# A change to a kernel

A Trainium2 kernel in raw Bass. Each change is traced through the code before it is run; then its result is given, and at the end why.

## The inputs

From the reference program:

~~~python
kernel_name = 'mk_adaln_ffn_d4_seqx_r8_621cd3'
~~~

The reference program's inputs, by name, type and shape:

~~~text
x: float32 [4, 256, 256]
fside_BxSxS_0: float32 [4, 256, 256]
cond_512: float32 [4, 64]
L0_cond_w: float32 [256]
L0_cond_u: float32 [256]
L0_ffn_gate_weight: float32 [128, 256]
L0_ffn_gate_up_proj: float32 [48, 192, 256]
L0_ffn_down_proj: float32 [48, 256, 96]
L0_ffn_old_to_new: int32 [128]
L1_cond_w: float32 [256]
L1_cond_u: float32 [256]
L1_ffn_router_w: float32 [8, 256]
L1_ffn_wg: float32 [8, 256, 176]
L1_ffn_wu: float32 [8, 256, 176]
L1_ffn_wd: float32 [8, 176, 256]
L1_ffn_sg: float32 [256, 352]
L1_ffn_su: float32 [256, 352]
L1_ffn_sd: float32 [352, 256]
L2_cond_w: float32 [256]
L2_cond_u: float32 [256]
L2_ffn_gate_w: float32 [14, 256]
L2_ffn_cls_w: float32 [14, 256]
L2_ffn_extra_scale: float32 [14]
L2_ffn_extra_bias: float32 [14]
L2_ffn_wg: float32 [14, 176, 256]
L2_ffn_wu: float32 [14, 176, 256]
L2_ffn_wd: float32 [14, 256, 176]
L2_ffn_sg: float32 [352, 256]
L2_ffn_su: float32 [352, 256]
L2_ffn_sd: float32 [256, 352]
L3_cond_w: float32 [256]
L3_cond_u: float32 [256]
L3_ffn_gate_weight: float32 [16, 256]
L3_ffn_fc_up_blocks_scale: float32 [16, 16, 128]
L3_ffn_fc_up_global_scale: float32 [1]
L3_ffn_fc_down_blocks_scale: float32 [16, 8, 256]
L3_ffn_fc_down_global_scale: float32 [1]
L3_ffn_fc_up_qweights: int32 [16, 256, 128]
L3_ffn_fc_down_qweights: int32 [16, 128, 256]
~~~

## The kernel

This version passes the check below. Parts that the changes do not touch are left out, as marked.

~~~python
from contextlib import ExitStack
import concourse.bass as bass
from concourse import mybir
P = 128
NB, NT, C = 4, 256, 256
TOK = NB * NT
KT = C // P
HALF = TOK // 2
TT = TOK // P
NL = 4
TD = 64
UNITS = KT * NB
WKV_IN = [(UNITS, 2 * UNITS), (0, 0), (3 * UNITS, UNITS), (0, 0)]
HB = 4
E0, KEPT, TOP0, CAP, I0 = 128, 48, 8, 96, 96
E1, I1, SH1 = 8, 176, 352
E2, I2, SH2 = 14, 176, 352
E3, I3, GROUP = 16, 128, 16
EPS = 1e-20
CH = [KEPT * I0 // P, -(-(E1 * I1 + SH1) // P), (E2 * I2 + SH2) // P, E3]
C0 = [sum(CH[:l]) for l in range(NL)]
S0 = [2 * c for c in C0]
GLU = C0[3]
KG = [2 * KEPT, 2 * (E1 + 1), 2 * (E2 + 1), 2 * E3]
UPC = 2 * KT * P
DN0 = UPC + P
WC = DN0 + C
GW = [E0, E1, 2 * E2, E3]
G0 = [sum(GW[:l]) for l in range(NL)]
NG = P // GROUP
QLOADS = 2 + KT + 1
assert all(c % 2 == 0 for c in CH)
F32, F32R, BF16, I32, U32 = (mybir.dt.float32, mybir.dt.float32r, mybir.dt.bfloat16,
                             mybir.dt.int32, mybir.dt.uint32)
ALU = mybir.AluOpType
ACT = mybir.ActivationFunctionType
AX = mybir.AxisListType.X
# ... lines 38 to 60 stand in the diff
        def sb(name, shape, dt=F32):
            return ctx.enter_context(nc.sbuf_tensor(name, shape, dt))
        def sem(name):
            return ctx.enter_context(nc.semaphore(name))
        x = sb("x", [P, KT, TOK])
        cnd = sb("cnd", [P, KT, TOK])
        c_hi = sb("c_hi", [P, KT, TOK], F32R)
        c_lo = sb("c_lo", [P, KT, TOK], F32R)
        R = sb("R", [P, NL * UNITS, NT])
        fs = sb("fs", [P, UNITS, NT])
# ... lines 71 to 81 left out
        wus = sb("wus", [P, NL, 2, KT])
# ... lines 83 to 89 left out
        w_hi = sb("w_hi", [P, 2, WC], F32R)
        w_lo = sb("w_lo", [P, 2, WC], F32R)
        act_g = sb("act_g", [P, 2, HALF])
        t = sb("t", [P, 2, HALF])
        h = sb("h", [P, 2, HALF])
        h_hi = sb("h_hi", [P, HB, HALF], F32R)
        h_lo = sb("h_lo", [P, HB, HALF], F32R)
        gws = sb("gws", [P, KT, sum(GW)])
        gates = sb("gates", [P, TOK], F32R)
        lg = sb("lg", [P, TT, E0])
        ex = sb("ex", [P, TT, E0])
# ... lines 101 to 107 stand in the diff
        r8 = sb("r8", [P, 4, TT])
        rcs = sb("rcs", [P, 2, E2])
        gsc = sb("gsc", [P, 2])
        keep_i = sb("keep_i", [P, E0], I32)
        keep = sb("keep", [P, 2, E0])
        o2n_ci = sb("o2n_ci", [P, 1], I32)
        o2n_c = sb("o2n_c", [P, 1])
        remap = sb("remap", [P, 2, 2 * KEPT], F32R)
        ident_s = sb("ident_s", [P, P])
        tri_s = sb("tri_s", [P, P])
        tri16 = sb("tri16", [P, P], BF16)
        ones16 = sb("ones16", [P, P], BF16)
        iota_s = sb("iota_s", [P, E0])
        y_ps = ctx.enter_context(nc.psum_tensor("y_ps", [P, KT, 2, HALF], F32))
        g_ps = ctx.enter_context(nc.psum_tensor("g_ps", [P, 2, HALF], F32))
        u_ps = ctx.enter_context(nc.psum_tensor("u_ps", [P, HALF], F32))
        r_ps = ctx.enter_context(nc.psum_tensor("r_ps", [P, 512], F32))
        in_x, in_fs, in_te, in_wu = sem("in_x"), sem("in_fs"), sem("in_te"), sem("in_wu")
        in_gw, in_rc = sem("in_gw"), sem("in_rc")
        raw_in = [sem("raw_in0"), sem("raw_in1")]
        q_in = [sem("q_in0"), sem("q_in1")]
        up_hi_ready, up_lo_ready, w_deq = sem("up_hi_ready"), sem("up_lo_ready"), sem("w_deq")
        down_hi_ready, down_lo_ready = sem("down_hi_ready"), sem("down_lo_ready")
        w_deq_part, sum_ready = sem("w_deq_part"), sem("sum_ready")
        g_ready, u_ready, gate_ready = sem("g_ready"), sem("u_ready"), sem("gate_ready")
        act_ready, t_ready, h_ready = sem("act_ready"), sem("t_ready"), sem("h_ready")
        h_hi_ready, h_lo_ready, y_done = sem("h_hi_ready"), sem("h_lo_ready"), sem("y_done")
        x_ready, sig_ready, c_ready = sem("x_ready"), sem("sig_ready"), sem("c_ready")
# ... lines 136 to 142 stand in the diff
        dif_ready, scan_ready, num_ready, R_ready = (sem("dif_ready"), sem("scan_ready"),
                                                     sem("num_ready"), sem("R_ready"))
        out_done = sem("out_done")
        block = ctx.enter_context(nc.Block())
# ... lines 147 to 152 stand in the diff
        def _(sp):
            def load_glu(c, slot):
                wait(sp, down_lo_ready, c - 1)
                sp.dma_start(raw[:, slot, :], wglu[bass.ds(c, 1)].rearrange("a p n -> p (a n)")
# ... lines 157 to 161 left out
            sp.dma_start(wus[:, :, :, :].rearrange("p a b c -> p (a b c)"), wu).then_inc(in_wu, 16)
# ... lines 163 to 175 left out
            def load_q(e, slot):
# ... lines 177 to 179 left out
                for k in range(KT + 1):
# ... lines 181 to 183 left out
                    src = src.rearrange("a g n -> (a g) n").unsqueeze(1).to_broadcast([NG, GROUP, n])
# ... lines 185 to 194 left out
            for n, (hf, m) in enumerate(BLOCKS):
                sp.wait_ge(x_ready, (NL - 1) * len(BLOCKS) + n + 1)
                sp.dma_start(out[m, :, hf * HALF:(hf + 1) * HALF], blk(x, hf, m)).then_inc(out_done, 16)
            sp.wait_ge(out_done, 16 * len(BLOCKS))
        @block.tensor
        def _(pe):
            def split_mm(dst, w_at, rhs_hi, rhs_lo, start, stop):
                n = 0
                for slot, cols, k in w_at:
                    for w, r in ((w_hi, rhs_hi), (w_hi, rhs_lo), (w_lo, rhs_hi)):
                        n += 1
                        mm = pe.matmul(dst, w[:, slot, cols], r(k), start=start and n == 1,
# ... lines 207 to 213 stand in the diff
                def hi(kt):
                    return c_hi[:, kt, tok]
                def lo(kt):
# ... lines 217 to 223 stand in the diff
                elif k < 2:
                    pe.wait_ge(h_ready, S0[3])
                else:
                    pe.wait_ge(act_ready, gs - 1)
                split_mm(g_ps[:, par, :], [(slot, col(j), j) for j in range(KT)], hi, lo,
                         True, True).then_inc(g_ready, 1)
                if layer < 3:
                    wait(pe, t_ready, gs)
# ... lines 232 to 249 stand in the diff
                for m in range(KT):
                    mm = split_mm(y_ps[:, m, hf, :], [(slot, slice(DN0 + m * P, DN0 + (m + 1) * P), 0)],
# ... lines 252 to 334 stand in the diff
                if glu:
                    act.wait_ge(raw_in[slot], (c - slot) * 8 + 16)
                    act.activation(w_hi[:, slot, 0:DN0], raw[:, slot, 0:DN0], ACT.Copy
                                   ).then_inc(up_hi_ready, 1)
                else:
                    act.wait_ge(w_deq, c - GLU + 1)
                    act.activation(w_hi[:, slot, 0:C], raw[:, slot, 0:C], ACT.Copy)
                    act.activation(w_hi[0:KG[3], slot, UPC:DN0], raw_sel[:, slot, :], ACT.Copy
                                   ).then_inc(up_hi_ready, 1)
# ... lines 344 to 392 stand in the diff
            act.activation(wexp[:, :, :], wexp[:, :, :], ACT.Exp, scale=-1.0).then_inc(wexp_ready, 1)
            act.wait_ge(kexp_ready, 1)
            act.activation(ek[:, :, :], ek[:, :, :], ACT.Exp).then_inc(kexp_ready, 1)
# ... lines 396 to 428 stand in the diff
            def link(ins):
                count[0] += 1
                ins.then_inc(dve_done, 1)
                dve.wait_ge(dve_done, count[0])
            def scans(q, src_q, buf):
                dec = decay[:, bass.ds(q, 1)].to_broadcast([P, NT])
                for n, (src, rev) in enumerate(((ekv, ekv_rev), (ek, ek_rev))):
                    dve.tensor_tensor_scan(fwd[:, buf, n, :], dec, unit(src, src_q), 0.0, ALU.mult, ALU.add)
                    last = dve.tensor_tensor_scan(bwd[:, buf, n, ::-1], dec, unit(rev, src_q), 0.0,
# ... lines 438 to 445 left out
            def ratio(q, buf):
                dve.wait_ge(R_ready, q * 3 + 2)
                dve.scalar_tensor_tensor(out=unit(R, q), in0=fwd[:, buf, 0, :],
                                         scalar=oscale[:, bass.ds(q, 1)], in1=fwd[:, buf, 1, :],
                                         op0=ALU.mult, op1=ALU.mult).then_inc(R_ready, 1)
                dve.wait_ge(R_ready, q * 3 + 3)
            dve.wait_ge(in_te, 16)
            dve.tensor_reduce(tfs[:, :], te[:, :, :], AX, ALU.add).then_inc(tf_ready, 1)
            dve.wait_ge(in_fs, 16)
            dve.tensor_scalar(ek[:, :, :], fs[:, :, :], 30.0, None, ALU.min).then_inc(kexp_ready, 1)
# ... lines 456 to 464 stand in the diff
            dve.tensor_copy(tri16[:, :], tri_s[:, :])
            dve.memset(ones16[:, :], 1.0)
            dve.tensor_copy(o2n_c[:, :], o2n_ci[:, :])
            link(dve.tensor_copy(keep[:, 0, :], keep_i[:, :]))
# ... lines 469 to 482 left out
            dve.tensor_tensor(decay[:, :].rearrange("p (a b) -> p a b", b=NB),
                              tdec[:, :].unsqueeze(1).to_broadcast(shape),
                              wexp[:, :, :].rearrange("p l k -> p (l k)").unsqueeze(2).to_broadcast(shape),
                              ALU.mult)
# ... lines 487 to 494 stand in the diff
                    ratio(i * 2 + r, r)
            scans(UNITS - 1, UNITS - 1, 1)
# ... lines 497 to 516 stand in the diff
                    ins = dve.max(v8[:, i, :], src[:, i, 0:n])
                link(ins)
                for i in range(TT):
                    ins = dve.max_index(i8[:, i, :], v8[:, i, :], src[:, i, 0:n])
# ... lines 521 to 528 left out
            def parts(g, n, one):
                if one:
                    link(dve.memset(g[:, :, n:n + 1], 1.0))
                    n += 1
                link(dve.tensor_copy(gcat[:, :, 0:n], g[:, :, 0:n]))
                dve.tensor_tensor(gcat[:, :, n:2 * n], g[:, :, 0:n], gcat[:, :, 0:n].bitcast(F32),
                                  ALU.subtract).then_inc(gcat_ready, 1)
# ... lines 536 to 578 stand in the diff
                    link(dve.reciprocal(r8[:, 3, :], r8[:, 1, :]))
                    link(dve.tensor_tensor(ex[:, :, 0:n], ex[:, :, 0:n], spread(r8[:, 3, :], n), ALU.mult))
                    link(dve.tensor_tensor(lg[:, :, 0:n], ex[:, :, 0:n],
                                           rcs[:, 1:2, :].to_broadcast([P, TT, n]), ALU.add))
                    top2(lg, n)
                    link(dve.tensor_tensor(ex[:, :, 0:n], ex[:, :, 0:n],
# ... lines 585 to 601 stand in the diff
                                              in1=r8[:, 2, :], op0=ALU.mult, op1=ALU.add))
                link(dve.reciprocal(r8[:, 3, :], r8[:, 2, :]))
                link(dve.tensor_tensor(ex[:, :, 0:n], ex[:, :, 0:n], spread(r8[:, 3, :], n), ALU.mult))
                parts(ex, n, layer == 1)
            def dequantize(e, slot):
                dve.wait_ge(q_in[slot], (e - slot) * (8 * QLOADS) + 16 * QLOADS)
                dve.wait_ge(down_lo_ready, e + (GLU - 1))
                up, dn = raw[:, slot, 0:C], raw[:, slot, DN0:WC]
                dve.scalar_tensor_tensor(out=up, in0=raw_q[:, slot, 0:C], scalar=-8.0,
                                         in1=raw_s[:, slot, 0:C], op0=ALU.add, op1=ALU.mult)
                dve.scalar_tensor_tensor(out=dn, in0=raw_q[:, slot, C:2 * C], scalar=-8.0,
                                         in1=raw_s[:, slot, C:2 * C], op0=ALU.add, op1=ALU.mult
                                         ).then_inc(w_deq_part, 1)
                dve.wait_ge(w_deq_part, e * 2 + 1)
                dve.tensor_scalar(up, up, gsc[:, 0:1], None, ALU.mult).then_inc(w_deq_part, 1)
                dve.tensor_scalar(dn, dn, gsc[:, 1:2], None, ALU.mult).then_inc(w_deq, 1)
            def weights_lo(slot, cols, hi_sem, lo_sem, c):
                dve.wait_ge(hi_sem, c + 1)
                dve.tensor_tensor(w_lo[:, slot, cols], raw[:, slot, cols],
                                  w_hi[:, slot, cols].bitcast(F32), ALU.subtract).then_inc(lo_sem, 1)
            def wkv(q, k):
                if k == 0:
                    scans(q, q % UNITS, 0)
                if k == 2:
# ... lines 626 to 667 stand in the diff
                return pool.tensor_tensor(dst, src, hi.bitcast(F32), ALU.subtract)
            def wkv_dif(q, src_q, buf):
                e, dv, d = unit(R, q), dif[:, buf, 0, :], dif[:, buf, 1, :]
                pool.tensor_tensor(d, e, unit(ek, src_q), ALU.subtract).then_inc(dif_ready, 1)
                pool.wait_ge(dif_ready, q * 2 + 1)
                pool.tensor_tensor(dv, d, unit(fs, src_q), ALU.mult).then_inc(dif_ready, 1)
# ... lines 674 to 701 left out
                def body(gs, c, k):
                    pool.wait_ge(h_hi_ready, gs + 1)
                    lo_part(h_lo[:, k % HB, :], h[:, k % 2, :], h_hi[:, k % HB, :]).then_inc(h_lo_ready, 1)
# ... lines 705 to 723 left out
    return sels, sel3, np.eye(P, dtype=np.float32), tri, iota
# ... lines 725 to 727 left out
    gate, up = (np.pad(a, ((0, 0), (0, pad))) for a in (gate, up))
    down = np.pad(down, ((0, pad), (0, 0)))
# ... lines 730 to 780 left out
~~~

## The check

Each version is built for the chip and then run in the instruction-level simulator with its race detector on. The run must end, and the outputs must be finite and agree with the reference within bounds. A version can fail by a data race, a semaphore race, a deadlock, NaN or inf, wrong values, a read of memory that it has not written, or a refusal by the build. The simulator fills memory that was never written with NaN and refuses most reads of bytes that still belong to an earlier tile.

## Change 1, to the kernel above

~~~diff
--- before.py
+++ after.py
@@ -38,23 +38,28 @@
 def wait(eng, sem, value):
     if not isinstance(value, int) or value > 0:
         eng.wait_ge(sem, value)
-def steps(eng, layer, body, behind=None):
+def place(layer, k):
+    if k < 4 or k >= 2 * CH[layer] - 4:
+        return k // 4 * 2 + k % 2, k % 4 // 2
+    return k // 2, k % 2
+def steps(eng, layer, body, behind=None, head=4):
     s0, c0, n = S0[layer], C0[layer], 2 * CH[layer]
-    for k in range(4):
-        body(s0 + k, c0 + k // 2, k)
+    for k in range(head):
+        body(s0 + k, c0 + place(layer, k)[0], k)
     q0, units = WKV_IN[layer]
-    split = 1 + (units if behind else 0)
-    if split > 1:
-        with eng.Fori(1, split) as i:
+    first, end = head // 4, n // 4 - 1
+    split = first + (units if behind else 0)
+    if split > first:
+        with eng.Fori(first, split) as i:
             for k in range(4):
-                body(i * 4 + (s0 + k), i * 2 + (c0 + k // 2), k + 4)
-                behind(i + (q0 - 1), k)
-    if split < n // 4 - 1:
-        with eng.Fori(split, n // 4 - 1) as i:
+                body(i * 4 + (s0 + k), i * 2 + (c0 + k // 2), head + k)
+                behind(i + (q0 - first), k)
+    if split < end:
+        with eng.Fori(split, end) as i:
             for k in range(4):
-                body(i * 4 + (s0 + k), i * 2 + (c0 + k // 2), k + 4)
+                body(i * 4 + (s0 + k), i * 2 + (c0 + k // 2), head + k)
     for k in range(n - 4, n):
-        body(s0 + k, c0 + k // 2, k)
+        body(s0 + k, c0 + place(layer, k)[0], k)
 def build(nc, xT, fT, cond, wu, o2n_row, o2n_col, gwT, rconst, gscale, wglu, wq, s_up, s_down, sel3,
           ident, tri, iota, out):
     with ExitStack() as ctx:
@@ -101,7 +106,7 @@
         sel = sb("sel", [P, TT, E0])
         sel16 = sb("sel16", [P, TT, E0], BF16)
         gcat = sb("gcat", [P, TT, E0], F32R)
-        gold = h_hi[:, :, :].rearrange("p (a b) n -> p a (b n)", a=2)
+        gold = h_hi[:, :, :].rearrange("p (a b) n -> p a b n", a=2)
         v8 = sb("v8", [P, TT, 8])
         i8 = sb("i8", [P, TT, 8], U32)
         if8 = sb("if8", [P, TT, 2])
@@ -136,7 +141,7 @@
         c_hi_ready, c_lo_ready = sem("c_hi_ready"), sem("c_lo_ready")
         logits_ready, lgt, rexp, rpe, gcat_ready = (sem("logits_ready"), sem("lgt"), sem("rexp"),
                                                     sem("rpe"), sem("gcat_ready"))
-        turned, gates_ready = sem("turned"), sem("gates_ready")
+        turned, gates_ready, gold_ready = sem("turned"), sem("gates_ready"), sem("gold_ready")
         dve_done, act_done = sem("dve_done"), sem("act_done")
         tf_ready, kexp_ready, ekv_ready = sem("tf_ready"), sem("kexp_ready"), sem("ekv_ready")
         uk_ready, euk_ready, wexp_ready = sem("uk_ready"), sem("euk_ready"), sem("wexp_ready")
@@ -147,6 +152,8 @@
         BLOCKS = [(hf, m) for hf in range(2) for m in range(KT)]
         def blk(tensor, hf, m):
             return tensor[:, m, hf * HALF:(hf + 1) * HALF]
+        def of_half(hf):
+            return slice(hf * TT // 2, (hf + 1) * TT // 2)
         def unit(tensor, q):
             return tensor[:, bass.ds(q, 1), :].rearrange("p a n -> p (a n)")
         @block.sync
@@ -207,7 +214,8 @@
                                        stop=stop and n == 3 * len(w_at), skip_group_check=True)
                 return mm
             def up(layer, gs, c, k):
-                hf, par, slot = k % 2, k % 2, (k // 2) % 2
+                off, hf = place(layer, k)
+                par, slot = k % 2, off % 2
                 tok = slice(hf * HALF, (hf + 1) * HALF)
                 def col(j):
                     return slice(j * P, (j + 1) * P)
@@ -217,7 +225,7 @@
                     return c_lo[:, kt, tok]
                 if hf == 0:
                     pe.wait_ge(up_lo_ready, c + 1)
-                if k < 2:
+                if k in (0, 2):
                     pe.wait_ge(c_lo_ready, 4 * layer + 2 * hf + 2)
                 if layer < 3:
                     wait(pe, h_ready, gs - 1)
@@ -232,18 +240,20 @@
                     split_mm(u_ps[:, :], [(slot, col(KT + j), j) for j in range(KT)], hi, lo,
                              True, True).then_inc(u_ready, 1)
             def gate(layer, gs, c, k):
-                hf, par, slot = k % 2, k % 2, (k // 2) % 2
+                off, hf = place(layer, k)
+                par, slot = k % 2, off % 2
                 tok = slice(hf * HALF, (hf + 1) * HALF)
-                if k < 1:
-                    pe.wait_ge(gates_ready, 2 * layer + 2)
+                if k in (0, 2):
+                    pe.wait_ge(gates_ready, 2 * layer + hf + 1)
                 wait(pe, act_ready, gs + 1)
                 if layer == 3:
                     wait(pe, h_ready, gs)
                 pe.matmul(g_ps[:, par, :] if layer < 3 else u_ps[:, :],
                           w_hi[0:KG[layer], slot, UPC:DN0], gates[0:KG[layer], tok],
                           start=True, stop=True, skip_group_check=True).then_inc(gate_ready, 1)
-            def down(gs, c, k, start):
-                hf, slot = k % 2, (k // 2) % 2
+            def down(layer, gs, c, k):
+                off, hf = place(layer, k)
+                slot, start = off % 2, k in (0, 2)
                 if hf == 0:
                     pe.wait_ge(down_lo_ready, c + 1)
                 pe.wait_ge(h_lo_ready, gs + 1)
@@ -252,83 +262,92 @@
                                   lambda _: h_hi[:, k % HB, :], lambda _: h_lo[:, k % HB, :], start,
                                   False)
                 mm.then_inc(y_done, 1)
-            def logits(layer, dst, tiles, n0):
-                for i in tiles:
-                    for kt in range(KT):
-                        mm = pe.matmul(dst(i), cnd[:, kt, i * P:(i + 1) * P],
-                                       gws[:, kt, G0[layer]:G0[layer] + GW[layer]],
-                                       start=kt == 0, stop=kt == KT - 1, skip_group_check=True)
-                return mm
-            def router(layer):
-                pe.wait_ge(c_ready, 4 * layer + 4)
-                if layer == 0:
+            def logits(layer, hf):
+                pe.wait_ge(c_ready, 4 * layer + 2 * hf + 2)
+                if layer == 0 and hf == 0:
                     pe.wait_ge(in_gw, 16)
                 n = GW[layer]
-                if layer:
-                    logits(layer, lambda i: r_ps[:, i * n:(i + 1) * n], range(TT), 0
-                           ).then_inc(logits_ready, 1)
-                else:
-                    yf = y_ps[:, 0, :, :].rearrange("p a n -> p (a n)")
-                    logits(0, lambda i: yf[:, i * n:(i + 1) * n], range(TT), 0).then_inc(logits_ready, 1)
-            def positions():
-                pos = y_ps[:, 1, :, :].rearrange("p a n -> p (a n)")
-                pe.wait_ge(rpe, 1)
-                for i in range(TT):
+                for i in range(TT)[of_half(hf)]:
+                    o = (i % (TT // 2) if layer == 0 else i) * n
+                    for kt in range(KT):
+                        mm = pe.matmul(y_ps[:, 0, hf if layer == 0 else 0, o:o + n],
+                                       cnd[:, kt, i * P:(i + 1) * P],
+                                       gws[:, kt, G0[layer]:G0[layer] + n],
+                                       start=kt == 0, stop=kt == KT - 1, skip_group_check=True)
+                if layer == 0 or hf == 1:
+                    mm.then_inc(logits_ready, 1)
+            def positions(hf):
+                pe.wait_ge(rpe, hf + 1)
+                for i in range(TT)[of_half(hf)]:
                     for j in range(i + 1):
-                        mm = pe.matmul(pos[:, i * E0:(i + 1) * E0],
-                                       (tri16 if j == i else ones16)[:, :], sel16[:, j, :],
-                                       start=j == 0, stop=j == i, skip_group_check=True)
+                        o = i % (TT // 2) * E0
+                        mm = pe.matmul(y_ps[:, 1, hf, o:o + E0], (tri16 if j == i else ones16)[:, :],
+                                       sel16[:, j, :], start=j == 0, stop=j == i, skip_group_check=True)
                 mm.then_inc(logits_ready, 1)
+            def turn0(hf):
+                pe.wait_ge(gcat_ready, hf + 1)
+                for part, src in enumerate((gcat[:, :, :].bitcast(F32), lg[:, :, :])):
+                    for i in range(TT // 2):
+                        mm = pe.transpose(y_ps[:, part, hf, i * P:(i + 1) * P],
+                                          src[:, hf * (TT // 2) + i, :], ident_s[:, :])
+                mm.then_inc(turned, 1)
+            def renumber(hf):
+                pe.wait_ge(gold_ready, hf * 2 + 2)
+                if hf:
+                    pe.wait_ge(gates_ready, 1)
+                for part in range(2):
+                    mm = pe.matmul(r_ps[0:KG[0], :], remap[:, part, :], gold[:, hf, part, :],
+                                   start=part == 0, stop=part == 1, skip_group_check=True)
+                mm.then_inc(turned, 1)
             def turn(layer):
-                if layer == 0:
-                    yf = y_ps[:, :, :, :].rearrange("p a b n -> p (a b n)")
-                    pe.wait_ge(gcat_ready, 1)
-                    gh = [gcat[:, :, :].bitcast(F32), lg[:, :, :]]
-                    for part in range(2):
-                        for i in range(TT):
-                            mm = pe.transpose(yf[:, part * TOK + i * P:part * TOK + (i + 1) * P],
-                                              gh[part][:, i, :], ident_s[:, :])
-                    mm.then_inc(turned, 1)
-                    pe.wait_ge(rexp, 5)
-                    for hf in range(2):
-                        if hf:
-                            pe.wait_ge(gates_ready, 1)
-                        for part in range(2):
-                            mm = pe.matmul(r_ps[0:KG[0], :], remap[:, part, :],
-                                           gold[:, part, hf * HALF:(hf + 1) * HALF],
-                                           start=part == 0, stop=part == 1, skip_group_check=True)
-                        mm.then_inc(turned, 1)
-                    return
-                pe.wait_ge(gcat_ready, 1 + layer)
+                pe.wait_ge(gcat_ready, 2 + layer)
                 kg = KG[layer]
-                for hf in range(2):
-                    if hf:
-                        pe.wait_ge(gates_ready, 2 * layer + 1)
+                for hf, bank in enumerate((r_ps[0:kg, :], y_ps[0:kg, 0, 1, :])):
                     for i in range(TT // 2):
-                        mm = pe.transpose(r_ps[0:kg, i * P:(i + 1) * P],
+                        mm = pe.transpose(bank[:, i * P:(i + 1) * P],
                                           gcat[:, hf * (TT // 2) + i, 0:kg].bitcast(F32), ident_s[:, :])
                     mm.then_inc(turned, 1)
             pe.wait_ge(in_rc, 7 * 16)
             for layer in range(NL):
-                router(layer)
+                for hf in range(2):
+                    logits(layer, hf)
                 def body(gs, c, k):
-                    if layer < 3:
+                    n = 2 * CH[layer]
+                    if k == 0:
+                        up(layer, gs, c, 0)
+                        if layer == 0:
+                            positions(0)
+                            turn0(0)
+                        up(layer, gs + 1, c + 1, 1)
+                        if layer == 0:
+                            renumber(0)
+                        else:
+                            turn(layer)
+                    elif k == 1 and layer == 0:
+                        gate(layer, gs, c, k)
+                        positions(1)
+                        return
+                    elif k == 2 and layer == 0:
+                        turn0(1)
                         up(layer, gs, c, k)
-                    else:
-                        if k == 0:
-                            up(layer, gs, c, 0)
-                        if k < 2 * CH[3] - 1:
+                        renumber(1)
+                    elif k >= 2 and layer < 3:
+                        up(layer, gs, c, k)
+                    elif layer == 3 and k < n - 1:
+                        if k < 4 or k >= n - 5:
+                            up(layer, gs + 1, C0[3] + place(3, k + 1)[0], k + 1)
+                        else:
                             up(layer, gs + 1, c + k % 2, k + 1)
-                    if k == 0:
-                        if layer == 0:
-                            positions()
-                        turn(layer)
                     gate(layer, gs, c, k)
-                    if k >= 2:
-                        down(gs - 2, c - 1, k - 2, k < 4)
-                steps(pe, layer, body)
-                for k in (2, 3):
-                    down(S0[layer] + 2 * CH[layer] - 4 + k, C0[layer] + CH[layer] - 1, k, False)
+                    if k in (2, 3, 4, 5) or k >= n - 2:
+                        down(layer, gs - 2, C0[layer] + place(layer, k - 2)[0], k - 2)
+                    elif k > 5:
+                        down(layer, gs - 2, c - 1, k - 2)
+                    if k == n - 2:
+                        down(layer, gs - 1, C0[layer] + place(layer, k - 1)[0], k - 1)
+                    if k == n - 1:
+                        down(layer, gs, c, k)
+                steps(pe, layer, body, head=8)
         @block.scalar
         def _(act):
             def up_hi(c, slot, glu):
@@ -344,49 +363,53 @@
             def down_hi(slot):
                 act.activation(w_hi[:, slot, DN0:WC], raw[:, slot, DN0:WC], ACT.Copy
                                ).then_inc(down_hi_ready, 1)
-            def cond_layer(layer):
-                for n, (hf, m) in enumerate(BLOCKS):
+            def sigmoid_x(layer, hf):
+                for m in range(KT):
                     if layer:
-                        act.wait_ge(x_ready, 4 * (layer - 1) + n + 1)
-                    elif n == 0:
+                        act.wait_ge(x_ready, 4 * (layer - 1) + 2 * hf + m + 1)
+                    elif hf == m == 0:
                         act.wait_ge(in_x, 16)
                     act.activation(blk(cnd, hf, m), blk(x, hf, m), ACT.Sigmoid).then_inc(sig_ready, 1)
-                for n, (hf, m) in enumerate(BLOCKS):
-                    act.wait_ge(c_ready, 4 * layer + n + 1)
+            def split_c(layer, hf):
+                for m in range(KT):
+                    act.wait_ge(c_ready, 4 * layer + 2 * hf + m + 1)
                     act.activation(blk(c_hi, hf, m), blk(cnd, hf, m), ACT.Copy).then_inc(c_hi_ready, 1)
             def router_act(layer):
                 n = GW[layer]
+                if layer == 0:
+                    for hf in range(2):
+                        act.wait_ge(lgt, hf + 1)
+                        act.activation(ex[:, of_half(hf), :], lg[:, of_half(hf), :], ACT.Exp
+                                       ).then_inc(rexp, 1)
+                    return
                 if layer == 2:
-                    act.wait_ge(logits_ready, 4)
+                    act.wait_ge(logits_ready, 4 + layer)
                     act.activation(lg[:, :, E2:2 * E2],
-                                   r_ps[:, 0:TT * n].rearrange("p (i e) -> p i e", i=TT)[:, :, E2:2 * E2],
+                                   y_ps[:, 0, 0, 0:TT * n].rearrange("p (i e) -> p i e", i=TT)[:, :, E2:2 * E2],
                                    ACT.Silu).then_inc(rexp, 1)
                     n = E2
                 if layer == 3:
-                    act.wait_ge(lgt, 4)
+                    act.wait_ge(lgt, 5)
                     act.activation(sel[:, :, 0:n], lg[:, :, 0:n], ACT.Exp, scale=-1.0).then_inc(act_done, 1)
                     act.wait_ge(act_done, 2)
                     act.activation(ex[:, :, 0:n], sel[:, :, 0:n], ACT.Ln, bias=1.0).then_inc(rexp, 1)
-                act.wait_ge(lgt, [1, 2, 3, 5][layer])
+                act.wait_ge(lgt, [0, 3, 4, 6][layer])
                 act.activation(ex[:, :, 0:n], lg[:, :, 0:n], ACT.Exp).then_inc(rexp, 1)
-            def turned_copy(layer):
+            def gold_copy(hf):
+                act.wait_ge(turned, 2 * hf + 1)
+                for part in range(2):
+                    act.activation(gold[:, hf, part, :], y_ps[:, part, hf, :], ACT.Copy
+                                   ).then_inc(gold_ready, 1)
+            def gates_copy(layer, hf):
+                act.wait_ge(turned, 2 * hf + 2 if layer == 0 else 3 + 2 * layer + hf)
                 kg = KG[layer]
-                if layer == 0:
-                    yf = y_ps[:, :, :, :].rearrange("p a b n -> p (a b n)")
-                    act.wait_ge(turned, 1)
-                    for part in range(2):
-                        for hf in range(2):
-                            o = part * TOK + hf * HALF
-                            act.activation(gold[:, part, hf * HALF:(hf + 1) * HALF], yf[:, o:o + HALF],
-                                           ACT.Copy).then_inc(rexp, 1)
-                for hf in range(2):
-                    act.wait_ge(turned, 1 + 2 * layer + hf + 1)
-                    act.activation(gates[0:kg, hf * HALF:(hf + 1) * HALF], r_ps[0:kg, :], ACT.Copy
-                                   ).then_inc(gates_ready, 1)
+                bank = r_ps[0:kg, :] if layer == 0 or hf == 0 else y_ps[0:kg, 0, 1, :]
+                act.activation(gates[0:kg, hf * HALF:(hf + 1) * HALF], bank, ACT.Copy
+                               ).then_inc(gates_ready, 1)
             def exp_uk(layer):
                 act.wait_ge(uk_ready, layer + 1)
-                q = slice(layer * UNITS, (layer + 1) * UNITS)
-                act.activation(R[:, q, :], R[:, q, :], ACT.Exp).then_inc(euk_ready, 1)
+                e = R[:, bass.ds(layer * UNITS, UNITS), :]
+                act.activation(e, e, ACT.Exp).then_inc(euk_ready, 1)
             act.wait_ge(in_wu, 16)
             act.activation(wexp[:, :, :], wus[:, :, 0, :], ACT.Exp).then_inc(act_done, 1)
             act.wait_ge(act_done, 1)
@@ -396,33 +419,67 @@
             exp_uk(0)
             act.wait_ge(tf_ready, 1)
             act.activation(tf[:, :], tfs[:, :], ACT.Sigmoid).then_inc(tf_ready, 1)
-            up_hi(0, 0, True)
+            with act.Fori(1, NL) as later:
+                exp_uk(later)
+            for hf in range(2):
+                sigmoid_x(0, hf)
+            for hf in range(2):
+                split_c(0, hf)
             for layer in range(NL):
-                cond_layer(layer)
-                if layer == 0:
-                    for later in range(1, NL):
-                        exp_uk(later)
+                wait(act, gate_ready, S0[layer])
+                for slot in range(2):
+                    up_hi(C0[layer] + slot, slot, layer < 3)
                 router_act(layer)
-                def body(gs, c, k):
+                def silu(gs, k):
                     par = k % 2
-                    if k == 0:
-                        turned_copy(layer)
                     act.wait_ge(g_ready, gs + 1)
                     wait(act, t_ready, gs - 1)
                     act.activation(act_g[:, par, :], g_ps[:, par, :], ACT.Silu if layer < 3 else ACT.Relu
                                    ).then_inc(act_ready, 1)
-                    slot = (k // 2) % 2
-                    last = k == 2 * CH[layer] - 2
-                    if par:
-                        wait(act, y_done, gs - 3)
+                def body(gs, c, k):
+                    n = 2 * CH[layer]
+                    slot = place(layer, k)[0] % 2
+                    if k == 0:
+                        silu(gs, 0)
+                        if layer == 0:
+                            gold_copy(0)
+                        silu(gs + 1, 1)
+                        gates_copy(layer, 0)
+                        if layer:
+                            gates_copy(layer, 1)
+                    elif k == 2 and layer == 0:
+                        gold_copy(1)
+                        silu(gs, k)
+                        gates_copy(0, 1)
+                    elif k > 1:
+                        silu(gs, k)
+                    if k == 1 or k == 2:
+                        if k == 1:
+                            wait(act, y_done, S0[layer])
+                        down_hi(k - 1)
+                    elif k == 3:
+                        act.wait_ge(gate_ready, gs)
+                        up_hi(C0[layer] + 2, 0, layer < 3)
+                    elif k == n - 4 or (4 <= k < n - 4 and k % 2 == 0):
+                        act.wait_ge(gate_ready, gs)
+                        up_hi(c + 1, 1 - slot, layer < 3)
+                    elif k == n - 3 or 4 <= k < n - 4:
+                        act.wait_ge(y_done, gs - 2)
                         down_hi(slot)
-                    elif not (last and layer == 3):
-                        wait(act, gate_ready, gs)
-                        up_hi(c + 1, 1 - slot, layer < 2 or (layer == 2 and not last))
+                    elif k == n - 2:
+                        act.wait_ge(y_done, gs - 2)
+                        down_hi(1)
+                    elif k == n - 1 and layer < NL - 1:
+                        sigmoid_x(layer + 1, 0)
                     act.wait_ge(h_ready, gs + 1)
                     wait(act, y_done, gs - 3)
-                    act.activation(h_hi[:, k % HB, :], h[:, par, :], ACT.Copy).then_inc(h_hi_ready, 1)
+                    act.activation(h_hi[:, k % HB, :], h[:, k % 2, :], ACT.Copy).then_inc(h_hi_ready, 1)
+                    if k == n - 1 and layer < NL - 1:
+                        split_c(layer + 1, 0)
                 steps(act, layer, body)
+                if layer < NL - 1:
+                    sigmoid_x(layer + 1, 1)
+                    split_c(layer + 1, 1)
         @block.vector
         def _(dve):
             count = [0]
@@ -456,9 +513,9 @@
             dve.wait_ge(in_wu, 16)
             def add_u(layer):
                 for kt in range(KT):
-                    q = layer * UNITS + kt * NB
-                    ins = dve.tensor_scalar(R[:, q:q + NB, :], fs[:, kt * NB:(kt + 1) * NB, :],
-                                            wus[:, layer, 1, kt:kt + 1], 30.0, ALU.add, ALU.min)
+                    u = wus[:, bass.ds(layer, 1), 1, kt:kt + 1].rearrange("p a b -> p (a b)")
+                    ins = dve.tensor_scalar(R[:, bass.ds(layer * UNITS + kt * NB, NB), :],
+                                            fs[:, kt * NB:(kt + 1) * NB, :], u, 30.0, ALU.add, ALU.min)
                 ins.then_inc(uk_ready, 1)
             add_u(0)
             dve.wait_ge(in_rc, 7 * 16)
@@ -487,8 +544,10 @@
             link(dve.tensor_scalar(oscale[:, :].rearrange("p (a b) -> p a b", b=NB),
                                    tf[:, :].unsqueeze(1).to_broadcast(shape), 0.2, 0.8,
                                    ALU.mult, ALU.add))
+            assert UNITS // 2 == NL
             scans(0, 0, 0)
             with dve.Fori(0, UNITS // 2 - 1) as i:
+                add_u(i + 1)
                 for r in range(2):
                     scans(i * 2 + (r + 1), i * 2 + (r + 1), 1 - r)
                     invert(i * 2 + r, r)
@@ -497,20 +556,32 @@
             for q in (UNITS - 2, UNITS - 1):
                 invert(q, q % 2)
                 ratio(q, q % 2)
-            def cond_layer(layer):
-                for n, (hf, m) in enumerate(BLOCKS):
-                    dve.wait_ge(sig_ready, 4 * layer + n + 1)
+            def cond(layer, hf):
+                for m in range(KT):
+                    dve.wait_ge(sig_ready, 4 * layer + 2 * hf + m + 1)
                     q = layer * UNITS + m * NB + hf * NB // 2
                     dve.tensor_tensor(blk(cnd, hf, m), blk(cnd, hf, m),
                                       R[:, q:q + NB // 2, :].rearrange("p a n -> p (a n)"), ALU.mult
                                       ).then_inc(c_ready, 1)
             def spread(v, n):
                 return v.unsqueeze(2).to_broadcast([P, TT, n])
+            def add_y(layer, hf):
+                dve.wait_ge(y_done, S0[layer] + 2 * CH[layer] - 2 + 2 * hf)
+                for m in range(KT):
+                    dve.tensor_tensor(blk(x, hf, m), blk(x, hf, m), y_ps[:, m, hf, :], ALU.add
+                                      ).then_inc(x_ready, 1)
+            def product(layer, gs, k):
+                par = k % 2
+                dve.wait_ge(act_ready, gs + 1)
+                if layer < 3:
+                    dve.wait_ge(u_ready, gs + 1)
+                other = u_ps[:, :] if layer < 3 else act_g[:, par, :]
+                dve.tensor_tensor(t[:, par, :], act_g[:, par, :], other, ALU.mult).then_inc(t_ready, 1)
             def softmax_parts(layer, src, n):
                 link(dve.tensor_reduce(r8[:, 0, :], src, AX, ALU.max))
                 dve.tensor_tensor(lg[:, :, 0:n], src, spread(r8[:, 0, :], n), ALU.subtract
                                   ).then_inc(lgt, 1)
-                dve.wait_ge(rexp, [1, 6, 8, 10][layer])
+                dve.wait_ge(rexp, [0, 3, 5, 7][layer])
                 link(dve.tensor_reduce(r8[:, 1, :], ex[:, :, 0:n], AX, ALU.add))
             def top2(src, n):
                 for i in range(TT):
@@ -536,43 +607,51 @@
             def magnitude(dst, src):
                 return dve.scalar_tensor_tensor(out=dst, in0=src, scalar=-1.0, in1=src, op0=ALU.mult,
                                                 op1=ALU.max)
-            def router0():
-                dve.wait_ge(logits_ready, 1)
-                yl = y_ps[:, 0, :, :].rearrange("p a (i e) -> p (a i) e", e=E0)
-                kb = keep[:, 1:2, :].to_broadcast([P, TT, E0])
-                link(dve.tensor_tensor(lg[:, :, :], yl, kb, ALU.add))
-                link(dve.tensor_reduce(r8[:, 0, :], lg[:, :, :], AX, ALU.max))
-                dve.tensor_tensor(lg[:, :, :], lg[:, :, :], spread(r8[:, 0, :], E0), ALU.subtract
-                                  ).then_inc(lgt, 1)
-                dve.wait_ge(rexp, 1)
-                for i in range(TT):
+            def router0_start(hf):
+                half = of_half(hf)
+                dve.wait_ge(logits_ready, hf + 1)
+                yl = y_ps[:, 0, hf, :].rearrange("p (i e) -> p i e", e=E0)
+                link(dve.tensor_tensor(lg[:, half, :], yl,
+                                       keep[:, 1:2, :].to_broadcast([P, TT // 2, E0]), ALU.add))
+                link(dve.tensor_reduce(r8[:, 0, half], lg[:, half, :], AX, ALU.max))
+                dve.tensor_tensor(lg[:, half, :], lg[:, half, :],
+                                  r8[:, 0, half].unsqueeze(2).to_broadcast([P, TT // 2, E0]),
+                                  ALU.subtract).then_inc(lgt, 1)
+            def router0(hf):
+                half = of_half(hf)
+                dve.wait_ge(rexp, hf + 1)
+                for i in range(TT)[half]:
                     ins = dve.max(v8[:, i, :], ex[:, i, :])
                 link(ins)
-                for i in range(TT):
+                for i in range(TT)[half]:
                     ins = dve.match_replace(lg[:, i, :], v8[:, i, :], ex[:, i, :], -1.0)
                 link(ins)
-                dve.tensor_scalar(sel16[:, :, :], lg[:, :, :], 0.0, None, ALU.is_lt).then_inc(rpe, 1)
-                link(dve.scalar_tensor_tensor(out=ex[:, :, :], in0=lg[:, :, :], scalar=0.0,
-                                              in1=ex[:, :, :], op0=ALU.is_lt, op1=ALU.mult))
-                link(dve.tensor_reduce(r8[:, 2, :], v8[:, :, :], AX, ALU.add))
-                link(dve.reciprocal(r8[:, 3, :], r8[:, 2, :]))
-                link(dve.tensor_tensor(ex[:, :, :], ex[:, :, :], spread(r8[:, 3, :], E0), ALU.mult))
-                dve.wait_ge(logits_ready, 2)
-                yp = y_ps[:, 1, :, :].rearrange("p a (i e) -> p (a i) e", e=E0)
-                link(dve.scalar_tensor_tensor(out=ex[:, :, :], in0=yp, scalar=CAP - 0.5,
-                                              in1=ex[:, :, :], op0=ALU.is_lt, op1=ALU.mult))
-                link(dve.tensor_copy(gcat[:, :, :], ex[:, :, :]))
-                dve.tensor_tensor(lg[:, :, :], ex[:, :, :], gcat[:, :, :].bitcast(F32), ALU.subtract
+                l, e = lg[:, half, :], ex[:, half, :]
+                dve.tensor_scalar(sel16[:, half, :], l, 0.0, None, ALU.is_lt).then_inc(rpe, 1)
+                link(dve.scalar_tensor_tensor(out=e, in0=l, scalar=0.0, in1=e, op0=ALU.is_lt,
+                                              op1=ALU.mult))
+                link(dve.tensor_reduce(r8[:, 2, half], v8[:, half, :], AX, ALU.add))
+                link(dve.reciprocal(r8[:, 3, half], r8[:, 2, half]))
+                link(dve.tensor_tensor(e, e, r8[:, 3, half].unsqueeze(2).to_broadcast([P, TT // 2, E0]),
+                                       ALU.mult))
+                if hf == 0:
+                    product(0, 0, 0)
+                dve.wait_ge(logits_ready, 3 + hf)
+                yp = y_ps[:, 1, hf, :].rearrange("p (i e) -> p i e", e=E0)
+                link(dve.scalar_tensor_tensor(out=e, in0=yp, scalar=CAP - 0.5, in1=e,
+                                              op0=ALU.is_lt, op1=ALU.mult))
+                link(dve.tensor_copy(gcat[:, half, :], e))
+                dve.tensor_tensor(l, e, gcat[:, half, :].bitcast(F32), ALU.subtract
                                   ).then_inc(gcat_ready, 1)
             def router(layer):
                 n = [E0, E1, E2, E3][layer]
-                rp = r_ps[:, 0:TT * GW[layer]].rearrange("p (i e) -> p i e", i=TT)
-                dve.wait_ge(logits_ready, layer + 2)
+                rp = y_ps[:, 0, 0, 0:TT * GW[layer]].rearrange("p (i e) -> p i e", i=TT)
+                dve.wait_ge(logits_ready, 4 + layer)
                 if layer == 1:
                     softmax_parts(1, rp, n)
                     top2(ex, n)
                 elif layer == 2:
-                    dve.wait_ge(rexp, 7)
+                    dve.wait_ge(rexp, 4)
                     link(dve.tensor_tensor(lg[:, :, 0:n], rp[:, :, 0:n], lg[:, :, E2:2 * E2], ALU.mult))
                     link(magnitude(lg[:, :, 0:n], lg[:, :, 0:n]))
                     softmax_parts(2, lg[:, :, 0:n], n)
@@ -585,17 +664,19 @@
                                            rcs[:, 0:1, :].to_broadcast([P, TT, n]), ALU.mult))
                     link(dve.tensor_scalar(ex[:, :, 0:n], ex[:, :, 0:n], 1.0, None, ALU.add))
                     link(dve.tensor_tensor(ex[:, :, 0:n], ex[:, :, 0:n], sel[:, :, 0:n], ALU.mult))
+                    product(layer, S0[layer], 0)
                     parts(ex, n, True)
                     return
                 else:
                     link(dve.tensor_scalar(ex[:, :, 32:32 + n], rp, 0.0, None, ALU.min))
                     link(dve.tensor_copy(lg[:, :, 64:64 + n], rp))
                     magnitude(lg[:, :, 0:n], lg[:, :, 64:64 + n]).then_inc(lgt, 1)
-                    dve.wait_ge(rexp, 9)
+                    dve.wait_ge(rexp, 6)
                     link(dve.tensor_tensor(lg[:, :, 32:32 + n], ex[:, :, 32:32 + n], ex[:, :, 0:n],
                                            ALU.subtract))
                     softmax_parts(3, lg[:, :, 32:32 + n], n)
                     top2(ex, n)
+                product(layer, S0[layer], 0)
                 link(dve.tensor_tensor(ex[:, :, 0:n], ex[:, :, 0:n], sel[:, :, 0:n], ALU.mult))
                 link(dve.tensor_reduce(r8[:, 2, :], ex[:, :, 0:n], AX, ALU.add))
                 link(dve.scalar_tensor_tensor(out=r8[:, 2, :], in0=r8[:, 1, :], scalar=EPS,
@@ -626,42 +707,57 @@
                     invert(q, 0)
                 if k == 3:
                     ratio(q, 0)
-            weights_lo(0, slice(0, UPC), up_hi_ready, up_lo_ready, 0)
+            def up_lo(c, slot, glu):
+                weights_lo(slot, slice(0, UPC if glu else C), up_hi_ready, up_lo_ready, c)
+            def down_lo(c, slot):
+                weights_lo(slot, slice(DN0, WC), down_hi_ready, down_lo_ready, c)
+            for hf in range(2):
+                cond(0, hf)
             for layer in range(NL):
-                cond_layer(layer)
+                for slot in range(2):
+                    up_lo(C0[layer] + slot, slot, layer < 3)
                 if layer == 0:
-                    for later in range(1, NL):
-                        add_u(later)
-                    router0()
+                    for hf in range(2):
+                        router0_start(hf)
+                    router0(0)
+                    router0(1)
                 else:
                     router(layer)
                 def body(gs, c, k):
-                    par, slot, n = k % 2, (k // 2) % 2, 2 * CH[layer]
-                    dve.wait_ge(act_ready, gs + 1)
-                    if layer < 3:
-                        dve.wait_ge(u_ready, gs + 1)
-                        dve.tensor_tensor(t[:, par, :], act_g[:, par, :], u_ps[:, :], ALU.mult
-                                          ).then_inc(t_ready, 1)
-                    else:
-                        dve.tensor_tensor(t[:, par, :], act_g[:, par, :], act_g[:, par, :], ALU.mult
-                                          ).then_inc(t_ready, 1)
+                    n = 2 * CH[layer]
+                    par, slot = k % 2, place(layer, k)[0] % 2
+                    if k == n - 1:
+                        add_y(layer, 0)
+                    if k > 0:
+                        product(layer, gs, k)
                     dve.wait_ge(t_ready, gs + 1)
                     dve.wait_ge(gate_ready, gs + 1)
                     wait(dve, h_lo_ready, gs - 1)
                     gate_ps = g_ps[:, par, :] if layer < 3 else u_ps[:, :]
                     dve.tensor_tensor(h[:, par, :], t[:, par, :], gate_ps, ALU.mult).then_inc(h_ready, 1)
-                    if not par and not (k == n - 2 and layer == 3):
-                        weights_lo(1 - slot, slice(0, UPC if layer < 2 or (layer == 2 and k < n - 2) else C),
-                                   up_hi_ready, up_lo_ready, c + 1)
-                    if par:
-                        weights_lo(slot, slice(DN0, WC), down_hi_ready, down_lo_ready, c)
-                        if (layer == 2 and k >= n - 3) or (layer == 3 and k < n - 4):
+                    loop_step = 4 <= k < n - 4
+                    if k == 3:
+                        up_lo(C0[layer] + 2, 0, layer < 3)
+                    elif k == n - 4 or (loop_step and not par):
+                        up_lo(c + 1, 1 - slot, layer < 3)
+                    elif k in (1, 2):
+                        down_lo(C0[layer] + k - 1, k - 1)
+                        if layer == 3:
+                            dequantize(1 + k, k - 1)
+                    elif k in (n - 3, n - 2) or loop_step:
+                        c_dn = c if loop_step else C0[layer] + CH[layer] - (n - 1 - k)
+                        s_dn = slot if loop_step else k - (n - 3)
+                        down_lo(c_dn, s_dn)
+                        if layer == 2 and not loop_step:
+                            dequantize(s_dn, s_dn)
+                        if layer == 3 and loop_step:
                             dequantize(c + (2 - GLU), slot)
+                    elif k == n - 1 and layer < NL - 1:
+                        cond(layer + 1, 0)
                 steps(dve, layer, body, wkv)
-                for n, (hf, m) in enumerate(BLOCKS):
-                    dve.wait_ge(y_done, S0[layer] + 2 * CH[layer] - 1 + hf)
-                    dve.tensor_tensor(blk(x, hf, m), blk(x, hf, m), y_ps[:, m, hf, :], ALU.add
-                                      ).then_inc(x_ready, 1)
+                add_y(layer, 1)
+                if layer < NL - 1:
+                    cond(layer + 1, 1)
         @block.gpsimd
         def _(pool):
             def lo_part(dst, src, hi):
~~~

### Trace

1. The diff in order.
- `place`/`steps`: a layer's first and last four steps become chunk pairs, half 0 of both chunks and then half 1; new `head`.
- `gold` becomes a per-half view of `h_hi`; new semaphore `gold_ready`; `of_half`.
- PE: `up`, `gate` and `down` use `place`. `logits`, `positions`, `turn0`, `renumber` and `turn` are split by half over `y_ps` and `r_ps`. The step body is rewritten with `head=8`, and the two trailing downs move into it.
- ACT: `sigmoid_x`, `split_c`, `gold_copy`, `gates_copy`; the `w_hi` conversions are rescheduled; `exp_uk` runs in a Fori.
- DVE: `add_u` runs in the scan loop; `cond`, `add_y`, `product`, a halved `router0`; the `w_lo` parts are rescheduled; `add_y(layer, 0)` moves into step n-1.

2. Constants. CH = 36, 14, 22, 16, so n = 72, 28, 44, 32, all multiples of four. `place` gives k=0..3 as (0,0), (1,0), (0,1), (1,1). For layer 0, k=68..71 give (34,0), (35,0), (34,1), (35,1). Every pair has its own k.

3. Do the loops cover all steps? With `head=4`, first=1 and end=17: 4 + 16·4 + 4 = 72. With `head=8`, first=2: 8 + 15·4 + 4 = 72. WKV in layer 0 has 16 units and split = 17 = end, with `behind(i + (8 - 1), k)` starting at q=8. Covered.

4. `add_u` in the loop: i=0..2 writes R layers 1..3 and brings `uk_ready` to 4. ACT's `act.Fori(1, NL)` waits for 2..4. The scans write R units 0..7, which are layer 0. Disjoint and counted.

5. Layer 0 router: can it deadlock? PE k=0 runs up(0), positions(0), turn0(0), up(1), renumber(0). turn0(0) waits for `gcat_ready` 1, and DVE gives that after `product(0, 0, 0)` and `logits_ready` 3 (logits 2, positions(0) 1). product(0) needs only up(0) and silu(0). up(1) waits for `t_ready` 1, given by that product. renumber(0) waits for `gold_ready` 2, from ACT after silu(0). gates_copy(0,0) waits for `turned` 2. At k=1 PE runs gate(1) and positions(1), giving `logits_ready` 4, so DVE finishes router0(1); turn0(1) and renumber(1) bring `turned` to 3 and 4, matching gold_copy(1) and gates_copy(0,1). No cycle.

6. Does `gold` collide with `h_hi`? gold half 0 is buffers 0 and 1, half 1 is 2 and 3. ACT writes h_hi[0] after `h_ready` 1, which needs gate(0), behind renumber(0) on PE. Buffers 2 and 3 need gate(2), behind renumber(1). The MATMULs complete in program order by the Trainium skill (TensorE page), so that closes it.

7. `y_ps` in layer 0: turn0(hf) overwrites the logits and positions banks after `gcat_ready` hf+1, which DVE posts after its reads. down(0) comes at k=2, after renumber(0) and so after `gold_ready` 2. Half 1 is first written at k=4, after renumber(1). Ordered.

8. PE downs over a layer, n=72. The head lines `k in (2, 3, 4, 5)` give down 0..3, with start at k=0 and k=2, the first write of each half. k=6 and k=7 give down 4 and 5 with c-1=2, right. Loop steps 8..67 give 6..65. k=68 gives 66 with c-1=33, right; k=69 gives 67, half 1, whose `c` goes unused.

9. The last two steps. `if k in (2, 3, 4, 5) or k >= n - 2: down(layer, gs - 2, ..., k - 2)`.
- k=70: down(68). Then `if k == n - 2: down(layer, gs - 1, ..., k - 1)` runs down(69).
- k=71: the first line runs down(69) again, since 71-2=69. Then `if k == n - 1: down(layer, gs, c, k)` runs down(71).
So does anything run down(70)? No line does. Step 69, chunk 35 half 0, is accumulated twice; step 70, chunk 34 half 1, is never added. The number of `y_done` increments is still 72, so the waits go on being met.

10. Is the second down(69) ordered with the reader of half 0? DVE at k=71 runs `add_y(layer, 0)` first: `dve.wait_ge(y_done, S0[layer] + 2 * CH[layer] - 2 + 2 * hf)` is 70. Downs 0..67 give 68, and down(68) and down(69) in step 70 give 70. The wait is thus met before PE's step 71, and DVE then reads `y_ps[:, m, 0, :]`.

11. PE's step 71 goes on with up(71), gate(71) and the repeated down(69), which writes `y_ps[:, m, 0, :]`, the same banks on all partitions.
- up(71) waits for `h_ready` 70 and `t_ready` 71, so for product(70); in DVE's program that stands before add_y.
- gate(71) waits for `act_ready` 72, silu(71). ACT runs it after h_hi(70), which needs h(70), again before add_y, and before `sigmoid_x(layer + 1, 0)`.
- down(69) waits for `down_lo_ready` 36 and `h_lo_ready` 70, both met before add_y.
The wait that does depend on add_y, `h_lo_ready` 72, belongs to down(71) and comes later. Nothing orders the DVE read with this PE write. The Trainium skill's PSUM page says a TensorE write and a VectorE read in one bank and quadrant at once is a collision that the hardware does not arbitrate.

12. Remaining places. Hi and lo weights at the tail: ACT `down_hi(1)` at k=70 waits for `y_done` 68, reached after down(67) in step 69; DVE `down_lo` follows at k=70, so PE's down(69) there can proceed. The run reaches the racing pair without hanging. Logits of layer 1 write `y_ps[:, 0, 0, ...]` after c_ready 6, hence after add_y(0,0). `turn(layer)` uses `y_ps[0:kg, 0, 1, :]` after `gcat_ready`, hence behind add_y(·,1) on DVE.

13. Weighing. The start of layer 0 closes. At its end the duplicate down of step n-3 rewrites the half 0 banks while add_y reads them, with no wait between; this holds on every schedule and repeats in each layer. The missing down(n-2) would also make the values wrong, but the unordered PSUM access is met first. The forecast is a data race on `y_ps` at the end of layer 0.

Verdict before the run: it fails with a data race (chance of passing: 3 in 100).

### Result

The version failed with a data race.

~~~text
RaceCondition: Single-core race (core 0)
READ(w_hi) without proper synchronization with prior op WRITE(w_hi) which is Activation instruction #234, but this READ is only synchronized with Activation instructions through #233.
Prior Instruction I-2073 : ACT Activation wait:S[y_done]>=67 out=[dt.float32r@w_hi_set+1536:[[1792, 128], [1, 256]]] in=[dt.float32@raw_set+1536:[[1792, 128], [1, 256]], 0, 1, 0] func=ActivationFunctionType.Copy  update:S[down_hi_ready]++1
Current Instruction I-596 :  PE Matmult wait:S[h_lo_ready]>=68 out=[dt.float32@y_ps_set+512:[[2048, 128], [1, 512]]] in=[dt.float32r@h_hi_set+1536:[[2048, 128], [1, 512]], dt.float32r@w_hi_set+1536:[[1792, 128], [1, 128]]] start_tensor_calc=False stop_tensor_calc=False tile_size=(128, 128) tile_position=(0, 0) 
~~~

## Trying a fix

PE's read, waiting for `h_lo_ready` 68, is `down(67)`: chunk 33, slot 1. The write is ACT's step 69, where `y_done` 67 covers only downs 0 to 66. Changed `place(0, 69)` gives chunk 35, so `down_hi(slot)` fills slot 1, though DVE step 69 expects chunk 34 in slot 0. Step n-3 must convert slot 0, last read by `down(65)`; a stronger wait would keep the wrong chunk. Steps 9 to 11's separate fault is real: `down(69)` runs twice, `down(70)` never; step n-1 needs `down(70)`. In layer 3, PE steps 3 and n-4 run `up(k + 1)` before `gate(k)`, but that `up` needs DVE's `up_lo`, issued after `h(k)`, hence after `gate(k)`: a cycle. With DVE's `up_lo` left after `h(k)`, those ups must follow the gate.

~~~diff
--- before.py
+++ after.py
@@ -334,5 +334,5 @@
                     elif k >= 2 and layer < 3:
                         up(layer, gs, c, k)
-                    elif layer == 3 and k < n - 1:
+                    elif layer == 3 and k < n - 1 and k not in (3, n - 4):
                         if k < 4 or k >= n - 5:
                             up(layer, gs + 1, C0[3] + place(3, k + 1)[0], k + 1)
@@ -340,9 +340,11 @@
                             up(layer, gs + 1, c + k % 2, k + 1)
                     gate(layer, gs, c, k)
-                    if k in (2, 3, 4, 5) or k >= n - 2:
+                    if layer == 3 and k in (3, n - 4):
+                        up(layer, gs + 1, C0[3] + place(3, k + 1)[0], k + 1)
+                    if k in (2, 3, 4, 5) or k == n - 2:
                         down(layer, gs - 2, C0[layer] + place(layer, k - 2)[0], k - 2)
-                    elif k > 5:
+                    elif 5 < k < n - 2:
                         down(layer, gs - 2, c - 1, k - 2)
-                    if k == n - 2:
+                    if k >= n - 2:
                         down(layer, gs - 1, C0[layer] + place(layer, k - 1)[0], k - 1)
                     if k == n - 1:
@@ -466,5 +468,5 @@
                     elif k == n - 3 or 4 <= k < n - 4:
                         act.wait_ge(y_done, gs - 2)
-                        down_hi(slot)
+                        down_hi(slot if k < n - 4 else 0)
                     elif k == n - 2:
                         act.wait_ge(y_done, gs - 2)
~~~

At step 69 slot 0 was last read by `down(65)`, inside `y_done` 67; step 70 fills slot 1 after `y_done` 68. Each down now runs once, half 0 ends at count 70, and `y_done` still totals n per layer. In layer 3 `gate(3)` and `gate(n - 4)` no longer stand behind an `up` that needs them, while every `up` still runs once. The left-out SP load waits remain a risk, as does a later layer's fault that the first race hid. A pass is more likely than not. Chance of passing: 80 in 100.

The patched version passed the check.

The pass bears out the three repairs together; no hunk was run alone, the layer 3 cycle was never seen as a hang, and the patched version was not run on a chip. The patch cures the faults. It gives up a small part of the change's order: in layer 3 `up(4)` and `up(n - 3)` no longer run ahead of `gate(3)` and `gate(n - 4)`. The printed lines show no other place to mend.

## Why change 1 failed

By the code, a slot may be refilled only after its last reader. Before the change, chunks ran in order: `down_hi` came on odd steps with `(k // 2) % 2`, and `y_done` gs - 3 covered that slot's last reader. Likewise, no wait may stand before the work that its increment needs. The Trainium skill's overview calls unsynchronised concurrent access to the same memory by independent engines a real hazard.

The trace in hindsight. The kind was right, but by a wrong cause: the race reported is on `w_hi`, not `y_ps`. Step 12 missed it: it took "ACT `down_hi(1)` at k=70" and passed over k = 69, which also calls slot 1. Its "The run reaches the racing pair without hanging" and step 13's "is met first" are false: the check stopped at down(67), before the second down(69). Step 13's "repeats in each layer" is false too: by the code layer 3 would hang at its step 3, which was not run. The fault of step 9 is real by the code; its race with `add_y` was never run, and the patched version lacks it.

To carry over. When a change reorders the first or last chunks of a double-buffered loop, compute the slot at each peeled step for every engine, check that the reuse wait covers the last reader of that very slot, and check that no engine waits there for work queued behind itself.
